# A change to a kernel

A Trainium2 kernel in raw Bass. Each change is traced through the code before it is run; then its result is given, and at the end why.

## The inputs

The reference program's inputs, by name, type and shape:

~~~text
x: float32 [4, 1024, 256]
ctx_1024: float32 [4, 77, 256]
g_xattn: float32 [2]
g_ffn: float32 [2]
L0_xattn_Wq: float32 [256, 256]
L0_xattn_Wk: float32 [256, 256]
L0_xattn_Wv: float32 [256, 256]
L0_xattn_Wo: float32 [256, 256]
L0_xattn_bo: float32 [256]
L0_ffn_w1: float32 [1024, 256]
L0_ffn_b1: float32 [1024]
L0_ffn_w2: float32 [256, 1024]
L0_ffn_b2: float32 [256]
L1_xattn_Wq: float32 [256, 256]
L1_xattn_bq: float32 [256]
L1_xattn_Wk: float32 [256, 256]
L1_xattn_bk: float32 [256]
L1_xattn_Wv: float32 [256, 256]
L1_xattn_bv: float32 [256]
L1_xattn_Wo: float32 [256, 256]
L1_xattn_bo: float32 [256]
L1_ffn_Wr: float32 [8, 256]
L1_ffn_W1: float32 [8, 1024, 256]
L1_ffn_b1: float32 [8, 1024]
L1_ffn_W2: float32 [8, 256, 1024]
L1_ffn_b2: float32 [8, 256]
~~~

## The kernel

This version passes the check below. Parts that the changes do not touch are left out, as marked.

~~~python
import numpy as np
import concourse.bass as bass
from concourse import mybir
from contextlib import ExitStack
F32, F16, BF16 = mybir.dt.float32, mybir.dt.float16, mybir.dt.bfloat16
I32, U16 = mybir.dt.int32, mybir.dt.uint16
ACT, ALU, AX = mybir.ActivationFunctionType, mybir.AluOpType, mybir.AxisListType
P = 128
B, S, D = 4, 1024, 256
NT = B * S // P
TB = S // P
GT = 4
GN = GT * P
NG = NT // GT
KC = D // P
# ... lines 16 to 22 left out
M = 1024
MC = M // P
E, TOPK = 8, 2
# ... lines 26 to 30 left out
WS = 32.0
MAGIC = 1.5 * 2.0 ** 23
HALF, MAGIC_H = 1536.0, MAGIC + 0x6600
LN_EPS, RMS_EPS, Q_EPS = 1e-5, 1e-6, 1e-5
NPB = 4
LATE = 4
# ... lines 37 to 50 left out
def build(nc, x, ctxT, g_att, g_ffn, attn_w, attn_bcol, attn_brow, fw1, fb1, fw2, fb2,
          wr, ew1, eb1, ew2, eb2, c32, c16, ind, selk, count, out):
    es = ExitStack()
    with es:
# ... lines 55 to 57 left out
        def sem(name):
            if name not in sems:
                sems[name] = es.enter_context(nc.semaphore(name))
            return sems[name]
        def after(engine, name, value):
            if not isinstance(value, int) or value > 0:
                engine.wait_ge(sem(name), value)
# ... lines 65 to 76 left out
        mhalf = sb("mhalf", [P, 8], F32)
        warm = sb("warm", [P, 1], F32)
# ... lines 79 to 99 left out
        ps = es.enter_context(nc.psum_tensor("ps", [P, 8, 512], F32))
# ... lines 101 to 161 left out
        w1q = fw.take([KC, M], F16)
# ... lines 163 to 174 left out
        xqT = fr.take([KC, TB * P], F16)
        diag = fr.take([4, P])
        D1 = fr.take([2, TB])
        ID1 = fr.take([2, TB])
        gl = fr.take([4, M])
# ... lines 180 to 244 left out
        lated = nc.dram_tensor("late", (LATE, P, 8 * M), F16, kind="Internal").ap()
# ... lines 246 to 248 left out
        block = es.enter_context(nc.Block())
        S0, PV0, WF, WT = 0, 2, 4, 6
# ... lines 251 to 262 stand in the diff
        def lo_split(n):
            on_pool = SLOTS["pool"]["lo"]
            mine = [m for m in range(NSLOT) if (m in on_pool) == (n in on_pool)]
            return "plo_pool" if n in on_pool else "plo_dve", len(mine), mine.index(n) + 1
        def chunk(e, ch):
            w = (ew1, ew2)[ch // 2]
            return w[e, ch * P:(ch + 1) * P, :] if ch < 2 else w[e, (ch - 2) * 4 * P:(ch - 1) * 4 * P, :].rearrange("(c p) n -> p c n", p=P)
        def load_weights(engine, e, ch):
            w = (ew1, ew2)[ch // 2]
            w = w[e, :, :] if isinstance(e, int) else w[bass.ds(e, 1), :, :].rearrange("a k n -> (a k) n")
            dst = wstg[:, ch, :] if ch < 2 else wstg[:, ch, :].rearrange("p (c n) -> p c n", c=4)
            src = w[ch * P:(ch + 1) * P, :] if ch < 2 else w[(ch - 2) * 4 * P:(ch - 1) * 4 * P, :].rearrange("(c p) n -> p c n", p=P)
            engine.wait_ge(sem("wlo_done"), 4 * e + ch + 1)
            engine.dma_start(dst, src).then_inc(sem(f"w_in{ch}"), 16)
        @block.sync
        def _(sp):
            def load_select(l):
                sp.dma_start(sels[l], selk.bitcast(F16)).then_inc(sem("sel_in"), 16)
            def layer_loads(l):
# ... lines 282 to 286 left out
                if l == 0:
                    sp.dma_start(X[:, 0:GT, :], x[0, 0:GN].rearrange("(t p) d -> p t d", p=P)).then_inc(sem("x_in"), 16)
# ... lines 289 to 300 left out
            def load_late(gi, k):
# ... lines 302 to 304 left out
                sp.dma_start(dst, chunk(E - LATE + k // 4, k % 4)).then_inc(sem(("late_in_even", "late_in_odd")[k % 2]), 16)
# ... lines 306 to 314 left out
            def fetch(n):
                cols = slice(n % 4 * 2 * M, (n % 4 + 1) * 2 * M)
                sp.dma_start(WE[:, E - LATE + n // 4, cols], lated[n // 4, :, cols]).then_inc(sem("late_loaded"), 16)
            layer_loads(0)
            sp.dma_start(X[:, GT:TB, :], x[0, GN:].rearrange("(t p) d -> p t d", p=P)).then_inc(sem("x_in1"), 16)
# ... lines 320 to 326 left out
            for k in range(2, NG):
                load_late(k, k)
                store_late(k - 1, k - 1)
                if k == NG - 2:
                    sp.wait_ge(sem("wq_ready"), 2)
                    sp.dma_start(fb1c, fb1.partition_broadcast(P)).then_inc(sem("fb_in"), 16)
# ... lines 333 to 340 stand in the diff
            sp.wait_ge(sem("h_ps"), NT)
            sp.wait_ge(sem("xb2_ready"), 2 * B)
# ... lines 343 to 355 left out
            for g in range(NG):
                sp.wait_ge(sem("rlo_ready"), g + 1)
                sp.dma_start(rout[:, g * GT:(g + 1) * GT, 0:2 * D], xr[:, g % 2].bitcast(U16)).then_inc(sem(("rows_even", "rows_odd")[g % 2]), 16)
                if g == 1:
                    store_x(NG - 1)
                    sp.dma_start(ladder, count.bitcast(F16).rearrange("p (n i) -> p n i", i=PC)).then_inc(sem("ladder_in"), 16)
                    sp.wait_ge(sem("late_out_even"), 16 * 2 * LATE)
                    sp.wait_ge(sem("late_out_odd"), 16 * 2 * LATE)
# ... lines 364 to 375 left out
        def _(pe):
            T = nc.tensor
            def keys(l, m):
                pe.wait_ge(sem("kv_in"), 16 * KV_DMAS * (l + 1))
                if l:
                    pe.wait_ge(sem("xqT_ready"), 2 * (m + 2))
                for c in range(KC):
                    last = T.matmul(ps[:, KEYB[l][m], 0:B * NK], wraw[:, 1, c, m * P:(m + 1) * P], cxt[:, c, :],
                                    start=c == 0, stop=c == KC - 1)
                last.then_inc(sem("kt_ps"), 1)
# ... lines 386 to 394 stand in the diff
                for k in range(KC):
                    T.matmul(o, cxt[:, k, b * NK:(b + 1) * NK], wraw[:, 2, k, :], start=k == 0, stop=False)
                T.matmul(o, one1[:, 0:NK], bvr, start=False, stop=True).then_inc(sem("v_ps"), 1)
            def select_values(l, b):
                pe.wait_ge(sem("sel_in"), 16 * (l + 1))
                pe.wait_ge(sem("vlo_ready"), B * l + (B if b or l else 3))
                after(pe, "v_ready", KC * (B * l + b))
# ... lines 402 to 420 left out
            def query_jobs(l, i, b, par, first=False):
# ... lines 422 to 425 left out
                def x_lo():
                    pe.wait_ge(sem("xlo_ready"), gi + 1)
                    transposes(WF + 1, xs[1]).then_inc(sem("xT_ps"), 1)
                def query(m):
                    pe.wait_ge(sem("xThi_ready"), gi + 1)
# ... lines 431 to 437 left out
                    T.matmul(ps[:, WF + m, :], WQ[:, 0, 1, cols], xT[:, 1, 1, :], start=False, stop=True).then_inc(sem("q_ps"), 1)
# ... lines 439 to 442 left out
                def max_scores(n, other=False):
                    base_ = OTHER[l] if other and n % 2 else WF
                    def run():
                        t, g = n // KC, n % KC
                        if n == 0:
# ... lines 448 to 450 left out
                            pe.wait_ge(sem("qlo_ready"), KC * (gi + 1))
# ... lines 452 to 465 left out
            def out_jobs(l, i):
                gi = i + NG * l
                def c_hi():
                    pe.wait_ge(sem("chi_ready"), gi + 1)
                    transposes(WT, cs[0]).then_inc(sem("cT_ps"), 1)
# ... lines 471 to 490 left out
            def scores(l, i, b, par, n):
# ... lines 492 to 504 left out
                T.matmul(o, indb[:, g, cols], mxT[:, par, :], start=False, stop=True).then_inc(sem("s_ps"), 1)
# ... lines 506 to 523 left out
            def weight_sums():
                pe.wait_ge(sem("w_sums"), 1)
                pe.wait_ge(sem("att_out"), 2)
                T.matmul(ps[:, 7, 0:2], onef, wsm[:, 0:2], start=True, stop=True).then_inc(sem("w_tot"), 1)
# ... lines 528 to 569 left out
            def attention(l):
                xh, xl, q0, q1, mxs, mt = query_jobs(l, 0, 0, 0, first=True)
                if l == 0:
                    keys(0, 0)
                    keys(0, 1)
                    context_values(0, 0)
# ... lines 576 to 586 stand in the diff
                    for job in (*mxs, mt):
                        job()
                else:
                    context_values(1, 1)
                    mxs[4]()
                    context_values(1, 2)
                    mxs[5]()
                    context_values(1, 3)
# ... lines 595 to 599 left out
                pe.wait_ge(sem("vlo_ready"), B * (l + 1))
                pe.wait_ge(sem("wsplit"), 2 * (l + 1))
                pe.wait_ge(sem("ind_in"), 32)
                scores(l, 0, 0, 0, 0)
                scores(l, 0, 0, 0, 1)
# ... lines 605 to 617 stand in the diff
            def xq_t(b, v):
                pe.wait_ge(sem("z_ready"), 2 * b + v + 1)
                if v:
                    pe.wait_ge(sem("xqT_ready"), 2 * b + 1)
# ... lines 622 to 624 left out
                for c in range(KC):
                    for t in range(GT):
                        last = T.transpose(dst[:, c, t * P:(t + 1) * P], low_halves(y8[:, GT * v + t, c * P:(c + 1) * P]), idf)
                last.then_inc(sem("xqT_ps"), 1)
            def first_bias(k, t):
                after(pe, "gl_ready", k - 1)
# ... lines 631 to 636 stand in the diff
                    if a:
                        pe.wait_ge(sem("xThi_ready"), NG + 1)
# ... lines 639 to 655 stand in the diff
                    dst = ps[:, TQ, :].bitcast(F16)
                    for c in range(MC):
                        last = T.transpose(dst[:, c * P:(c + 1) * P], low_halves(gl[:, t % 4, c * P:(c + 1) * P]), idf)
                    last.then_inc(sem("hqT_ps"), 1)
                def project(k, t):
                    pe.wait_ge(sem("hqT_ready"), k + 2)
                    after(pe, "ffn_out", k - 1)
                    for c in range(MC):
                        last = T.matmul(ps[:, YB[t % 2], 0:D], hqT[:, t % 2, c, :], w2q[:, c, :], start=c == 0, stop=c == MC - 1)
                    last.then_inc(sem("y_ps"), 1)
# ... lines 666 to 672 stand in the diff
                        if t == 1:
                            xq_t(b, 1)
# ... lines 675 to 678 left out
                def behind(k, t, first=False):
                    for name, job in (("transpose", hidden_t), ("project", project)):
                        lag = LAGS[name]
                        if due(t, lag, first):
                            job(k - lag, (t - lag) % TB)
# ... lines 684 to 701 stand in the diff
                assert LAGS["transpose"] == 3
                assert LAGS["project"] == 4
# ... lines 704 to 744 left out
            def experts():
                pe.wait_ge(sem("ex_ready"), 1)
                pe.wait_ge(sem("wlo_done"), 4 * (E - LATE) + 4)
                pe.wait_ge(sem("late_loaded"), 16 * 4 * LATE)
# ... lines 749 to 759 left out
                def hidden(j, par, e):
                    pe.wait_ge(sem("xsT_ready"), j + 2)
                    for q in range(4):
                        pe.wait_ge(sem("gelu_done"), 4 * j + q + 1)
                        for m in (2 * q, 2 * q + 1):
                            n = 0
                            for a, w in ((0, 0), (1, 0), (0, 1)):
                                for c in range(KC):
                                    lw = WE[:, bass.ds(e, 1), a * 2 * M + c * M + m * P:a * 2 * M + c * M + (m + 1) * P].rearrange("p a n -> p (a n)")
                                    last = T.matmul(ps[:, H1 + q, (m % 2) * ST:(m % 2 + 1) * ST], lw, xsT[:, par, w, c, :],
                                                    start=n == 0, stop=n == 5)
                                    n += 1
                        last.then_inc(sem("eh_ps"), 1)
# ... lines 773 to 803 left out
        def _(act):
            A = nc.scalar
            def exp_table():
                A.activation(warm[:], mhalf[:, 0:1], ACT.Exp)
            def keys_hi(l, m):
                act.wait_ge(sem("kv_in"), 16 * KV_DMAS * (l + 1))
                act.wait_ge(sem("kt_ps"), KC * l + m + 1)
                A.activation(KTs[l][:, 0, m, :], ps[:, KEYB[l][m], 0:B * NK], ACT.Identity, bias=bcol[:, 2 + m:3 + m]).then_inc(sem("khi_ready"), 1)
            def values_hi(l, b):
                act.wait_ge(sem("v_ps"), B * l + b + 1)
                A.copy(vss[l][0:NK, b, 0, :], ps[0:NK, VALB[l][b], 0:D]).then_inc(sem("vhi_ready"), 1)
            def weights_hi():
                act.wait_ge(sem("prep_in"), 16 * PREP_DMAS)
                for w, dst in ((0, WQ), (3, WO)):
                    A.mul(dst[:, 0, :, :], wraw[:, w, :, :], WS).then_inc(sem("whi_ready"), 1)
            def more_keys(l, i, n):
                if i == 0 and n == 0:
                    act.wait_ge(sem("kb0_ready"), l + 1)
# ... lines 822 to 829 left out
            def half(l, i, par, front, back):
                gi = i + NG * l
                qp = 1 - par
                def exp(n):
# ... lines 834 to 841 left out
                    A.activation(PT[0:rows, n % 2, :], src, ACT.Exp, scale=HD ** -0.5 / WS).then_inc(sem("p_ready"), 1)
# ... lines 843 to 858 left out
            def late_hi(k, step, q):
                raw = lraw[k // NG][k % 2][:, q * LC:(q + 1) * LC]
                if step == 0:
# ... lines 862 to 864 left out
                    A.mul(raw, raw, WS).then_inc(sem("late_scaled"), 1)
                else:
                    act.wait_ge(sem("late_scaled"), LP * k + q + 1)
                    A.copy(lsplit[k // NG][k % 2][:, 0, q * LC:(q + 1) * LC], raw).then_inc(sem("late_hi"), 1)
            def x_hi(gi):
                act.wait_ge(sem("xT_ps"), 2 * gi + 1)
                A.copy(xT[:, 0, :, :], ps[:, WF, :].bitcast(F16).rearrange("p (c n) -> p c n", c=KC)).then_inc(sem("xThi_ready"), 1)
            def q_hi(gi, par, m):
                act.wait_ge(sem("q_ps"), KC * gi + m + 1)
                A.activation(qT[:, par, 0, m, :], ps[:, WF + m, :], ACT.Identity, bias=bcol[:, m:m + 1]).then_inc(sem("qhi_ready"), 1)
            def m_t(gi, par):
                act.wait_ge(sem("mxT_ps"), gi + 1)
                A.copy(mxT[:, par, :], ps[:, WF, :].bitcast(BF16)[:, 0:GN]).then_inc(sem("mxT_ready"), 1)
            def c_hi(gi):
                act.wait_ge(sem("cT_ps"), 2 * gi + 1)
                A.copy(cT[:, 0, :, :], ps[:, WT, :].bitcast(F16).rearrange("p (c n) -> p c n", c=KC)).then_inc(sem("cThi_ready"), 1)
# ... lines 881 to 883 left out
            def attention(l):
                g0 = NG * l
                if l == 0:
# ... lines 887 to 889 left out
                    values_hi(0, 0)
                    values_hi(0, 1)
                    act.wait_ge(sem("c_in"), 64)
                    A.activation(gsc[:, 2:4], gsr[:, 2:4], ACT.Tanh).then_inc(sem("tanh"), 1)
# ... lines 894 to 903 stand in the diff
                        values_hi(1, b)
                m_t(g0, 0)
                for b in range(B):
                    batch(l, b, first=b == 0, last=b == B - 1)
                for q in range(LP + 1):
                    if q < LP:
                        late_hi(NG * (l + 1) - 1, 0, q)
                    if q:
# ... lines 912 to 917 stand in the diff
            def router_hi(g):
# ... lines 919 to 935 stand in the diff
                def hidden_t(k, t):
                    act.wait_ge(sem("hqT_ps"), k + 1)
                    A.activation(hqT[:, t % 2, :, :], ps[:, 6, :].bitcast(F16).rearrange("p (c n) -> p c n", c=MC), ACT.Copy,
                                 bias=-HALF).then_inc(sem("hqT_ready"), 1)
                def multiple(k, t):
                    act.wait_ge(sem("s2_ready"), k + 1)
                    g = gl[:, t % 4, :]
                    A.activation(g, g, ACT.Copy, bias=MAGIC_H, scale=S2[:, t % 4:t % 4 + 1]).then_inc(sem("zz_ready"), 1)
                def weights(b, ch):
                    act.wait_ge(sem("whi_cast"), 4 * b + ch + 1)
                    A.mul(wstg[:, ch, :], wstg[:, ch, :], WS).then_inc(sem("whi_done"), 1)
# ... lines 947 to 961 stand in the diff
                    lag = LAGS["evacuate"]
                    if due(t, lag, first):
                        hidden_t(k - lag, (t - lag) % TB)
                def multiply(k, t, first=False):
# ... lines 966 to 972 stand in the diff
                evacuate(NT, TB)
# ... lines 974 to 982 stand in the diff
                    act.wait_ge(sem("rxn_ready"), g + 1)
                    after(act, ("rows_even", "rows_odd")[g % 2], 16 * (g // 2))
                    after(act, "rT_ps", 2 * (g - 1))
                    A.copy(xr[:, g % 2, :, 0:D], rxns[g % 2]).then_inc(sem("rhi_ready"), 1)
                def rows_t(g):
                    if g == 1:
                        act.wait_ge(sem("late_out_even"), 16 * 2 * LATE)
                        act.wait_ge(sem("late_out_odd"), 16 * 2 * LATE)
                    for a in range(2):
                        act.wait_ge(sem("rT_ps"), 2 * g + a + 1)
                        A.copy(xrT[g % 2][:, a], ps[:, RT[g % 2] + a, :].bitcast(F16).rearrange("p (c n) -> p c n", c=KC)).then_inc(sem("rT_ready"), 1)
# ... lines 994 to 999 left out
                A.activation(wts[:, 0, :], wts[:, 0, :], ACT.Exp).then_inc(sem("exp_ready"), 1)
                A.activation(warm[:], mhalf[:, 0:1], ACT.Gelu)
            def experts():
                act.wait_ge(sem("ind_in"), 32)
                act.wait_ge(sem("ex_ready"), 1)
                def gelu(j):
                    e = act.value_load(exi[0:1, j:j + 1] if isinstance(j, int) else exi[0:1, bass.ds(j, 1)], min_val=0, max_val=E - 1)
                    for q in range(4):
                        act.wait_ge(sem("eh_ps"), 4 * j + q + 1)
                        act.wait_ge(sem("hlo_ready"), 4 * j + q + 1)
                        for v in range(2):
                            last = A.activation(gel[:, q, v * ST:(v + 1) * ST], ps[:, 1 + q, v * ST:(v + 1) * ST], ACT.Gelu,
                                                bias=b1t[:, bass.ds(e * MC + 2 * q + v, 1)], scale=1.0 / WS)
                        last.then_inc(sem("gelu_done"), 1)
# ... lines 1014 to 1027 left out
        def _(dve):
            V_ = nc.vector
            base = [0, 0]
            def link(ins, wait=after):
# ... lines 1032 to 1045 left out
            def next_keys(m):
                dve.wait_ge(sem("kv_in"), 16 * KV_DMAS * 2)
                dve.wait_ge(sem("kt_ps"), KC + m + 1)
                V_.tensor_scalar(KTs[1][:, 0, m, :], ps[:, KEYB[1][m], 0:B * NK], bcol[:, 2 + m:3 + m], None, ALU.add).then_inc(sem("khi_ready"), 1)
# ... lines 1050 to 1054 left out
            def values_lo(l, b):
                dve.wait_ge(sem("vhi_ready"), B * l + b + 1)
                V_.tensor_tensor(vss[l][0:NK, b, 1, :], ps[0:NK, VALB[l][b], 0:D], vss[l][0:NK, b, 0, :],
                                 ALU.subtract).then_inc(sem("vlo_ready"), 1)
# ... lines 1059 to 1061 left out
            def weights_lo(l, n):
                w, dst = ((0, WQ), (3, WO))[n]
# ... lines 1064 to 1075 stand in the diff
            def masked_values(l, b, gs=range(KC)):
                for g in gs:
# ... lines 1078 to 1084 left out
                               ).then_inc(sem(("xThi_ready", "xTlo_ready")[a]), 1)
# ... lines 1086 to 1106 left out
            def x_lo(gi):
                dve.wait_ge(sem("xT_ps"), 2 * gi + 2)
                V_.tensor_copy(xT[:, 1, :, :], ps[:, WF + 1, :].bitcast(F16).rearrange("p (c n) -> p c n", c=KC)).then_inc(sem("xTlo_ready"), 1)
            def q_lo(gi, par, m):
                dve.wait_ge(sem("qhi_ready"), KC * gi + m + 1)
                V_.scalar_tensor_tensor(qT[:, par, 1, m, :], ps[:, WF + m, :], bcol[:, m:m + 1], qT[:, par, 0, m, :],
                                        ALU.add, ALU.subtract).then_inc(sem("qlo_ready"), 1)
# ... lines 1114 to 1207 left out
            def front(b, part, tiles_=range(TB)):
# ... lines 1209 to 1225 left out
                elif part == "scale":
# ... lines 1227 to 1230 left out
                    V_.reciprocal(ID1[:, b % 2], D1[:, b % 2]).then_inc(sem("d1_ready"), 1)
# ... lines 1232 to 1279 left out
            def batch(l, b, first=False, last=False):
# ... lines 1281 to 1296 left out
                half(l, 2 * b, 0, True, not last, not first, extra, masks.get(0))
                half(l, 2 * b + 1, 1, not last, not last, True, extra, masks.get(1))
            def attention(l):
                if l == 0:
# ... lines 1301 to 1304 left out
                    keys_lo(0, 1)
                    norm(0, 0)
# ... lines 1307 to 1320 stand in the diff
                        maxima(0, n, other=OTHER[0])
                    dve.wait_ge(sem("tanh"), 2)
# ... lines 1323 to 1354 left out
            def ffn():
                def peak(k, t):
                    dve.wait_ge(sem("gl_ready"), k + 1)
# ... lines 1358 to 1372 left out
                def weights(b, ch):
                    dve.wait_ge(sem(f"w_in{ch}"), 16 * (b + 1))
                    c0 = (ch // 2) * 4 * M + (ch % 2) * M
                    V_.tensor_scalar(WE[:, b, c0:c0 + M], wstg[:, ch, :], WS, None, ALU.mult).then_inc(sem("whi_cast"), 1)
# ... lines 1377 to 1382 left out
                def first_weights(n):
                    weights_hi(n)
                    weights_lo(1, n)
# ... lines 1386 to 1389 left out
                            5: lambda: first_weights(1), 6: lambda: first_rows(1)}
                def batch(b, first=False, last=False):
# ... lines 1392 to 1399 stand in the diff
                            next_keys(b - KEYS_IN[0])
                        if last and t in FIRST_AT:
                            FIRST_AT[t]()
                def behind(k, t, b, first=False):
                    lag = LAGS["small"]
                    if due(t, lag, first):
                        small(k - lag, (t - lag) % TB)
                    lag = LAGS["add"]
                    if due(t, lag, first):
                        add(k - lag, (t - lag) % TB, b if t >= lag else b - 1)
                dve.sem_inc(sem("hqT_ready"), 1)
                for b in range(B):
                    batch(b, first=b == 0, last=b == B - 1)
                peak(NT - 1, TB - 1)
                small(NT - 1, TB - 1)
                dve.wait_ge(sem("h_ps"), NT)
                first_keys(1)
                add(NT - 4, TB - 4, B - 1)
                for m in range(KC):
# ... lines 1419 to 1425 stand in the diff
                maxima(NG, 2, other=OTHER[1])
                values_lo(1, 0)
                add(NT - 1, TB - 1, B - 1)
                assert LAGS["add"] == 4
            def router():
# ... lines 1431 to 1436 left out
                dve.wait_ge(sem("late_out_even"), 16 * 2 * LATE)
                dve.wait_ge(sem("late_out_odd"), 16 * 2 * LATE)
# ... lines 1439 to 1582 left out
            V_.memset(mhalf[:], -0.5).then_inc(sem("half_set"), 1)
# ... lines 1584 to 1591 left out
        def _(pool):
# ... lines 1593 to 1614 left out
            def rsqrt(gi):
                hold(pool, "var_ready", gi + 1)
                link(G.tensor_scalar(rstd[:, 0:GT], mv[:, 0:GT, 1], LN_EPS, None, ALU.add))
                G.tensor_tensor(rstd[:, 0:GT], rstd[:, 0:GT], mhalf[:, 0:GT], ALU.pow).then_inc(sem("rstd_ready"), 1)
            def x_lo(gi):
                hold(pool, "xhi_ready", gi + 1)
                G.tensor_tensor(xs[1], xn.rearrange("p t d -> p (t d)"), xs[0], ALU.subtract).then_inc(sem("xlo_ready"), 1)
# ... lines 1622 to 1627 left out
            def scales(b, part):
                var = fmv[:, :, 1]
                if part == 0:
                    hold(pool, "fvar_ready", b + 1)
                    link(G.tensor_scalar(VE, var, LN_EPS, None, ALU.add))
                    G.tensor_tensor(RS_, VE, mhalf[:], ALU.pow).then_inc(sem("frs_ready"), 1)
                else:
# ... lines 1635 to 1638 left out
                    G.tensor_tensor(R2, R2, mhalf[:], ALU.pow).then_inc(sem("frs_ready"), 1)
# ... lines 1640 to 1671 left out
            def router_rsqrt(n, t0, t1):
                pool.wait_ge(sem("rvar_ready"), n + 1)
                link(G.tensor_scalar(rrs[:, t0:t1], rmv[:, t0:t1, 1], LN_EPS, None, ALU.add))
                G.tensor_tensor(rrs[:, t0:t1], rrs[:, t0:t1], mhalf[:, 0:1].to_broadcast([P, t1 - t0]), ALU.pow).then_inc(sem("rrs_ready"), 1)
            def batch(l, b, first=False, last=False):
# ... lines 1677 to 1679 left out
                half(l, 2 * b, 0, not last, not first, extra)
                half(l, 2 * b + 1, 1, not last, True, extra)
            def unscale(k):
                hold(pool, "d1_ready", k // TB + 1)
                after(pool, "h_ps", k - 3)
                G.tensor_scalar(diag[:, k % 4, :], idf, ID1[:, k // TB % 2, k % TB:k % TB + 1], 1.0, ALU.mult, ALU.mult).then_inc(sem("diag_ready"), 1)
            def attention(l):
                pool.wait_ge(sem("half_set"), 1)
                if l == 0:
# ... lines 1689 to 1694 stand in the diff
                x_lo(NG * l + 1)
                for b in range(B):
                    batch(l, b, first=b == 0, last=b == B - 1)
# ... lines 1698 to 1702 left out
            def weights_lo(e, ch):
                hold(pool, "whi_done", 4 * e + ch + 1)
                c0 = (ch // 2) * 4 * M + (ch % 2) * M
                hi, lo = (WE[:, e, c:c + M] if isinstance(e, int) else WE[:, bass.ds(e, 1), c:c + M].rearrange("p a n -> p (a n)")
                          for c in (c0, c0 + 2 * M))
                G.tensor_tensor(lo, wstg[:, ch, :], hi, ALU.subtract).then_inc(sem("wlo_done"), 1)
            def ffn():
                def bias(b, v):
                    pool.wait_ge(sem("fb2_ready"), 1)
                    pool.wait_ge(sem("fnorm_ready"), 2 * b + 2)
                    xb = X[:, b * TB + v * GT:b * TB + (v + 1) * GT, :]
                    G.tensor_tensor(xb, xb, fb2c.unsqueeze(1).to_broadcast([P, GT, D]), ALU.add).then_inc(sem("xb2_ready"), 1)
                def hidden_rsqrt(k, t):
# ... lines 1716 to 1718 left out
                    G.tensor_tensor(RR[:, c], RR[:, c], mhalf[:, 0:1], ALU.pow).then_inc(sem("rr_ready"), 1)
# ... lines 1720 to 1723 left out
                def batch(b, first=False, last=False):
                    for t in range(TB):
                        if not last and t in (1, 2):
                            scales(b + 1, t - 1)
                        hidden_rsqrt(TB * b + t, t)
                        if not last or t < TB - 3:
# ... lines 1730 to 1735 stand in the diff
                            rsqrt(NG)
                        if last and t == 3:
# ... lines 1738 to 1745 stand in the diff
                pool.wait_ge(sem("h_ps"), NT)
                for g in range(KC):
                    keys_lo(1, 0, g)
                weights_lo(E - LATE - 1, 3)
# ... lines 1750 to 1843 left out
~~~

## The check

Each version is built for the chip and then run in the instruction-level simulator with its race detector on. The run must end, and the outputs must be finite and agree with the reference within bounds. A version can fail by a data race, a semaphore race, a deadlock, NaN or inf, wrong values, a read of memory that it has not written, or a refusal by the build. The simulator fills memory that was never written with NaN and refuses most reads of bytes that still belong to an earlier tile.

## Change 1, to the kernel above

~~~diff
--- before.py
+++ after.py
@@ -251,12 +251,12 @@
         def due(t, lag, first):
             return (t >= lag or not first) and t - TB < lag
         NSLOT = KC * NC5
-        WEIGHTS_AT = (1, 4, 6, 7)
+        WEIGHTS_AT = (2, 4, 6, 7), *((1, 4, 6, 7),) * (B - 1)
         SELECT_AT, SELB = (0, 0, 3, 5), (2, 6)
-        KEYB, VALB = ((2, 3), (1, 1)), ((1, 2, 3, 1), (1, 0, 1, 0))
+        KEYB, VALB = ((2, 3), (1, 1)), ((1, 2, 3, 1), (1, 1, 0, 1))
         OTHER = 6, 2
         KEYS_IN = 1, 2
-        HB = (2, 4)
+        HB = (4, 2)
         RT, LGB = (4, 2), 1
         EARLY_ROWS = (NG - 3) * GT
         assert LATE == B and E == 2 * LATE and NG == 2 * LATE
@@ -333,8 +333,10 @@
                     sp.dma_start(fb2c, fb2.partition_broadcast(P)).then_inc(sem("fb_in"), 16)
             store_late(NG - 1, NG - 1)
             sp.wait_ge(sem("att_out"), 2 * NG)
+            for ch in range(4):
+                load_weights(sp, 0, ch)
             layer_loads(1)
-            with sp.Fori(0, E - LATE) as e:
+            with sp.Fori(1, E - LATE) as e:
                 e = sp.snap(e)
                 for ch in range(4):
                     load_weights(sp, e, ch)
@@ -386,9 +388,9 @@
             def context_values(l, b):
                 if l == 0 and b in (1, 2):
                     pe.wait_ge(sem("klo_ready"), b)
-                if b == 3 or l and b == 2:
-                    pe.wait_ge(sem("vlo_ready"), B * l + b - 1)
-                if l and b == 1:
+                if b == 3 or l and b == 1:
+                    pe.wait_ge(sem("vlo_ready"), B * l + (b + 1) // 2)
+                if l and b == 2:
                     pe.wait_ge(sem("ffn_out"), NT)
                 pe.wait_ge(sem("one_set"), 1)
                 o = ps[0:NK, VALB[l][b], 0:D]
@@ -576,11 +578,11 @@
                     context_values(0, 1)
                     pe.wait_ge(sem("c_in"), 64)
                     xh()
+                    context_values(0, 2)
                     xl()
                     pe.wait_ge(sem("wsplit"), 1)
                     q0()
                     q1()
-                    context_values(0, 2)
                     context_values(0, 3)
                     select_values(0, 0)
                     pe.wait_ge(sem("kb0_ready"), 1)
@@ -605,13 +607,18 @@
                 for b in range(B):
                     batch(l, b, first=b == 0, last=b == B - 1)
                 c_hi, c_lo, p0, p1 = out_jobs(l, NG - 1)
-                c_hi()
                 if l == 0:
                     xq_t(0, 0)
                     pe.wait_ge(sem("wq_ready"), 2)
                     pe.wait_ge(sem("fb_in"), 32)
                     first_bias(0, 0)
+                    hidden(0, 0)
+                c_hi()
+                if l == 0:
+                    first_bias(1, 1)
                 c_lo()
+                if l == 0:
+                    hidden(0, 1)
                 p0()
                 p1()
             TQ, YB = 6, (7, 0)
@@ -631,6 +638,14 @@
                 pe.wait_ge(sem("diag_ready"), k + 1)
                 for h in range(2):
                     T.matmul(ps[:, HB[t % 2] + h, :], diag[:, t % 4, :], fb1c[:, h * 512:(h + 1) * 512], start=True, stop=False)
+            def hidden(b, t):
+                if t % GT == 0:
+                    pe.wait_ge(sem("xqT_ready"), 2 * b + t // GT + 1)
+                for h in range(2):
+                    for c in range(KC):
+                        last = T.matmul(ps[:, HB[t % 2] + h, :], xqT[:, c, t * P:(t + 1) * P],
+                                        w1q[:, c, h * 512:(h + 1) * 512], start=False, stop=c == KC - 1)
+                last.then_inc(sem("h_ps"), 1)
             def ffn():
                 def first_rows(a):
                     pe.wait_ge(sem(("xhi_ready", "xlo_ready")[a]), NG + 1)
@@ -639,17 +654,6 @@
                     else:
                         pe.wait_ge(sem("xqT_ready"), 2 * B)
                     transposes(1, xs[a]).then_inc(sem("xT_ps"), 1)
-                def hidden(b, t):
-                    k = TB * b + t
-                    if k:
-                        first_bias(k, t)
-                    if t % GT == 0:
-                        pe.wait_ge(sem("xqT_ready"), 2 * b + t // GT + 1)
-                    for h in range(2):
-                        for c in range(KC):
-                            last = T.matmul(ps[:, HB[t % 2] + h, :], xqT[:, c, t * P:(t + 1) * P],
-                                            w1q[:, c, h * 512:(h + 1) * 512], start=False, stop=c == KC - 1)
-                    last.then_inc(sem("h_ps"), 1)
                 def hidden_t(k, t):
                     pe.wait_ge(sem("zz_ready"), k + 1)
                     pe.wait_ge(sem("hqT_ready"), k + 1)
@@ -666,7 +670,9 @@
                 def batch(b, first=False, last=False):
                     for t in range(TB):
                         k = TB * b + t
-                        hidden(b, t)
+                        if k > 1:
+                            first_bias(k, t)
+                            hidden(b, t)
                         if not last and t == TB - 1:
                             xq_t(b + 1, 0)
                         behind(k, t, first)
@@ -684,18 +690,19 @@
                 for b in range(B):
                     batch(b, first=b == 0, last=b == B - 1)
                 q0, q1, mxs = query_jobs(1, 0, 0, 0, first=True)[2:5]
-                pe.wait_ge(sem("gl_ready"), NT)
+                pe.wait_ge(sem("gl_ready"), NT - 1)
                 pe.wait_ge(sem("wsplit"), 3)
                 q0()
                 q1()
                 behind(NT, TB)
+                context_values(1, 0)
                 behind(NT + 1, TB + 1)
                 hidden_t(NT - 1, TB - 1)
                 pe.wait_ge(sem("kb0_ready"), 2)
                 mxs[0]()
+                pe.wait_ge(sem("gl_ready"), NT)
                 mxs[1]()
                 project(NT - 2, TB - 2)
-                context_values(1, 0)
                 mxs[2]()
                 project(NT - 1, TB - 1)
                 mxs[3]()
@@ -894,10 +901,10 @@
                     A.activation(gsc[:, 4:6], gsr[:, 0:2], ACT.Tanh).then_inc(sem("tanh"), 1)
                     weights_hi()
                     x_hi(0)
+                    values_hi(0, 2)
                     act.wait_ge(sem("bq_ready"), 1)
                     q_hi(0, 0, 0)
                     q_hi(0, 0, 1)
-                    values_hi(0, 2)
                     values_hi(0, 3)
                 else:
                     for b in range(1, B):
@@ -912,6 +919,10 @@
                         late_hi(NG * (l + 1) - 1, 1, q - 1)
                 if l:
                     router_hi(0)
+                else:
+                    xq_copy(0, 0)
+                    A.activation(warm[:], mhalf[:, 0:1], ACT.Gelu)
+                    gelu(0, 0)
                 c_hi(NG * (l + 1) - 1)
                 if l:
                     router_hi(1)
@@ -919,17 +930,18 @@
                 act.wait_ge(sem("rxn_ready"), g + 1)
                 act.wait_ge(sem("late_lo"), LP * (2 * NG - 1 + g))
                 A.copy(xr[:, g, :, 0:D], rxns[0]).then_inc(sem("rhi_ready"), 1)
+            def xq_copy(b, v):
+                act.wait_ge(sem("xqT_ps"), 2 * b + v + 1)
+                A.activation(xqT[:, :, v * GN:(v + 1) * GN], ps[:, 1, :].bitcast(F16).rearrange("p (c n) -> p c n", c=KC), ACT.Copy,
+                             bias=-HALF).then_inc(sem("xqT_ready"), 1)
+            def gelu(k, t):
+                act.wait_ge(sem("h_ps"), k + 1)
+                after(act, "hqT_ps", k - 3)
+                h = HB[t % 2]
+                A.activation(gl[:, t % 4, :].rearrange("p (a n) -> p a n", a=2), ps[:, h:h + 2, :], ACT.Gelu,
+                             scale=D1[:, k // TB % 2, t:t + 1]).then_inc(sem("gl_ready"), 1)
             def ffn():
-                def xq_copy(b, v):
-                    act.wait_ge(sem("xqT_ps"), 2 * b + v + 1)
-                    A.activation(xqT[:, :, v * GN:(v + 1) * GN], ps[:, 1, :].bitcast(F16).rearrange("p (c n) -> p c n", c=KC), ACT.Copy,
-                                 bias=-HALF).then_inc(sem("xqT_ready"), 1)
-                def gelu(k, t):
-                    act.wait_ge(sem("h_ps"), k + 1)
-                    after(act, "hqT_ps", k - 3)
-                    h = HB[t % 2]
-                    A.activation(gl[:, t % 4, :].rearrange("p (a n) -> p a n", a=2), ps[:, h:h + 2, :], ACT.Gelu,
-                                 scale=D1[:, k // TB % 2, t:t + 1]).then_inc(sem("gl_ready"), 1)
+                def square(k, t):
                     act.wait_ge(sem("gl_ready"), k + 1)
                     A.activation(fsq, gl[:, t % 4, :], ACT.Square, scale=M ** -0.5,
                                  accum_out=MS[:, t % 4:t % 4 + 1]).then_inc(sem("ms_ready"), 1)
@@ -947,15 +959,17 @@
                 def batch(b, first=False, last=False):
                     for t in range(TB):
                         k = TB * b + t
-                        gelu(k, t)
+                        if k:
+                            gelu(k, t)
+                        square(k, t)
                         if not last and t == TB - 1:
                             xq_copy(b + 1, 0)
                         multiply(k, t, first)
                         evacuate(k, t, first)
-                        if t - 1 in WEIGHTS_AT:
-                            weights(b, WEIGHTS_AT.index(t - 1))
+                        if t - 1 in WEIGHTS_AT[b]:
+                            weights(b, WEIGHTS_AT[b].index(t - 1))
                         if t == 0 and b:
-                            weights(b - 1, len(WEIGHTS_AT) - 1)
+                            weights(b - 1, 3)
                         if t == 1:
                             xq_copy(b, 1)
                 def evacuate(k, t, first=False):
@@ -966,7 +980,6 @@
                     lag = LAGS["multiple"]
                     if due(t, lag, first):
                         multiple(k - lag, (t - lag) % TB)
-                xq_copy(0, 0)
                 for b in range(B):
                     batch(b, first=b == 0, last=b == B - 1)
                 multiply(NT, TB)
@@ -974,9 +987,9 @@
                 multiply(NT + 1, TB + 1)
                 evacuate(NT + 1, TB + 1)
                 evacuate(NT + 2, TB + 2)
+                values_hi(1, 0)
                 exp_table()
-                values_hi(1, 0)
-                weights(B - 1, len(WEIGHTS_AT) - 1)
+                weights(B - 1, 3)
                 assert LAGS["multiple"] == 2 and LAGS["evacuate"] == 3
             def router():
                 def row_hi(g):
@@ -1064,12 +1077,13 @@
                 dve.wait_ge(sem("whi_ready"), 2 * l + n + 1)
                 V_.scalar_tensor_tensor(dst[:, 1, :, :], wraw[:, w, :, :], WS, dst[:, 0, :, :],
                                         ALU.mult, ALU.subtract).then_inc(sem("wsplit"), 1)
-            def first_keys(l):
-                for g in range(KC):
+            def first_keys(l, gs=range(KC)):
+                for g in gs:
                     last = V_.tensor_tensor(KB[:, 0, 0, g, :].rearrange("p (h k) -> p h k", k=NK),
                                             KTs[l][:, 0, g, 0:NK].unsqueeze(1).to_broadcast([P, HG, NK]),
                                             maskk.unsqueeze(2).to_broadcast([P, HG, NK]), ALU.mult)
-                last.then_inc(sem("kb0_ready"), 1)
+                if gs[-1] == KC - 1:
+                    last.then_inc(sem("kb0_ready"), 1)
             def ones():
                 dst = V.rearrange("p b n (j v) -> p (b n j) v", v=VW)[:, :, HD].rearrange("p (a n) -> p a n", a=B * KC)
                 V_.tensor_copy(dst, maskone.unsqueeze(1).to_broadcast([P, B * KC, 6 * NC5]))
@@ -1307,14 +1321,15 @@
                     values_lo(0, 0)
                     values_lo(0, 1)
                     dve.wait_ge(sem("c_in"), 64)
-                    first_keys(0)
+                    weights_lo(0, 0)
+                    first_keys(0, (0,))
+                    x_lo(0)
+                    first_keys(0, (1,))
+                    values_lo(0, 2)
+                    weights_lo(0, 1)
                     ones()
-                    weights_lo(0, 0)
-                    x_lo(0)
-                    weights_lo(0, 1)
                     q_lo(0, 0, 0)
                     q_lo(0, 0, 1)
-                    values_lo(0, 2)
                     values_lo(0, 3)
                     zero_maxima(0)
                     for n in range(KC * GT):
@@ -1392,8 +1407,8 @@
                     for t in range(TB):
                         k = TB * b + t
                         behind(k, t, b, first)
-                        if t in WEIGHTS_AT and not (last and t == WEIGHTS_AT[-1]):
-                            weights(b, WEIGHTS_AT.index(t))
+                        if t in WEIGHTS_AT[b] and not (last and t == WEIGHTS_AT[b][-1]):
+                            weights(b, WEIGHTS_AT[b].index(t))
                         for part, of in () if last else FRONT_AT.get(t, ()):
                             front(b + 1, part, of)
                         if b in KEYS_IN and t == 4:
@@ -1419,7 +1434,7 @@
                     first_query(m)
                     q_lo(NG, 0, m)
                 add(NT - 3, TB - 3, B - 1)
-                weights(B - 1, len(WEIGHTS_AT) - 1)
+                weights(B - 1, 3)
                 maxima(NG, 0, other=OTHER[1])
                 maxima(NG, 1, other=OTHER[1])
                 add(NT - 2, TB - 2, B - 1)
@@ -1689,6 +1704,7 @@
                     rsqrt(0)
                     x_lo(0)
                     pool.wait_ge(sem("c_in"), 64)
+                    pool.wait_ge(sem("qlo_ready"), KC)
                     for g in range(KC):
                         keys_lo(0, 0, g)
                 rsqrt(NG * l + 1)
@@ -1730,6 +1746,8 @@
                             unscale(TB * b + t + 3)
                         if t or b:
                             output_factor(TB * b + t - 1, (t - 1) % TB)
+                        if first and t in (1, 2):
+                            bias(0, t - 1)
                         if not last and t in (4, 6):
                             bias(b + 1, t // 5)
                         if last and t == 1:
@@ -1738,8 +1756,6 @@
                             x_lo(NG)
                         if t % 2 and (t > 1 or not first):
                             weights_lo(b if t > 1 else b - 1, t // 2 - 1 if t > 1 else 3)
-                bias(0, 0)
-                bias(0, 1)
                 for b in range(B):
                     batch(b, first=b == 0, last=b == B - 1)
                 output_factor(NT - 1, TB - 1)
~~~

### Trace

1. Inventory, in diff order.
- `WEIGHTS_AT` becomes a tuple of B tuples. `VALB[1]` goes (1,0,1,0) to (1,1,0,1). `HB` goes (2,4) to (4,2).
- SP: expert 0's four loads (`w_in0..3`, `wlo_done`) precede `layer_loads(1)`; the `Fori` starts at 1.
- PE `context_values`: other waits per b (banks 0, 1).
- PE attention start: `context_values(0,2)` (bank 3) moves between `xh` and `xl`.
- PE attention end, l=0: `xq_t`, `first_bias(0,0)` and `hidden(0,0)` precede `c_hi`; `first_bias(1,1)` precedes `c_lo`; `hidden(0,1)` precedes `p0`. `hidden` moves out of `ffn` without its bias call.
- PE ffn tail: `gl_ready` waits NT-1, then NT; `context_values(1,0)` is earlier.
- ACT: `values_hi(0,2)` earlier; `xq_copy(0,0)`, a Gelu warm-up and `gelu(0,0)` before `c_hi`; `square` split out; `values_hi(1,0)` before `exp_table`.
- DVE: `first_keys` split; prologue reordered; weights indexed per b.
- Pool: waits `qlo_ready` KC; `bias(0,0)` and `bias(0,1)` move into batch 0.

2. `(2, 4, 6, 7), *((1, 4, 6, 7),) * (B - 1)`: the star takes the whole product, giving four tuples. For b=0, DVE runs chunk 0 at t=2, ACT at t=3 (`t - 1 in WEIGHTS_AT[b]`), Pool `weights_lo(0,0)` at t=3. Later chunks: DVE 4, 6, 7; ACT 5, 7, then t=0 of the next batch with index 3; Pool 5, 7, then t=1. For b=3, DVE skips t=7 and does index 3 after the loop, ACT too. Every `whi_cast` precedes its `whi_done`, with no back edge.

3. SP loads. e=0 waits `wlo_done` 1..4 and the loop continues at 5, so `w_in` counts still match 16*(b+1). Could SP stick before `layer_loads(1)`? Pool's `weights_lo(0,ch)` needs the load first, so the first four increments come from elsewhere; `4 * (E - LATE) + 4` in `experts` confirms four extra. Their site is left out. Nothing printed makes them need layer 1's loads.

4. Layer 0 start. PE `context_values(0,2)` waits `klo_ready` 2, which DVE gives in `keys_lo(0,1)` before `norm(0,0)`; bank 3 is then free of keys. ACT: `weights_hi`, `x_hi(0)` (`xT_ps` 1, before ctx 2 on PE), `values_hi(0,2)` (`v_ps` 3). DVE: `weights_lo(0,0)` gives `wsplit` 1 for WQ, key half 0, `x_lo` (`xT_ps` 2), key half 1 with `kb0_ready`, `values_lo(0,2)` (`vhi_ready` 3), `weights_lo(0,1)`, ones, `q_lo`. PE reaches q0 needing `wsplit` 1 and x parts: all available. `select_values(0,0)` needs `vlo_ready` 3, given before `q_lo`. No cycle.

5. `first_keys`: `gs[-1] == KC - 1` is false for (0,), true for (1,) and for `range(KC)`. One increment per layer, on the later DVE instruction. The Trainium skill's ScalarE/VectorE/GpSimdE queues are strict FIFO, as its PSUM page says, and the first write was already covered only by the last one's increment; now more DVE operations lie between.

6. Pool waits `qlo_ready` 2 before `keys_lo(0,0,g)`. Does `q_lo` need that Pool work? Its chain is `qhi_ready`, `q_ps`, `wsplit`, `xlo_ready` (Pool `x_lo(0)`, before the wait) and `bq_ready`. Pool's layer-0 prologue is fully printed and has no bq producer, so this closes unless `keys_lo` makes it; its body is left out and the name speaks against that.

7. PE attention end. `xq_t(0,0)` writes bank 1, once a score bank: the last value products, earlier in PE order, waited on `plo_pool`, whose Pool producer had waited on `p_ready`, so the exps have read it. `first_bias(0,0)` writes banks 4, 5. Can out projections live there? Before the change `hidden(0,1)` went to 4, 5 right after `p0`/`p1` with `gl_ready` wait 0, so a projection there would have raced; WF was last used for queries, maxima and `mxT`, read before the last scores. `first_bias(1,1)` writes 2, 3 after `c_hi`'s `chi_ready`, as the old first bias did.

8. Cycle test: PE `hidden(0,0)` waits `xqT_ready` 1; ACT gives it from `xq_copy(0,0)` on `xqT_ps` 1, before its own `c_hi`. `gelu(0,0)` waits `h_ps` 1, issued before PE `c_hi`. ACT then waits `cT_ps`. `z_ready` was already needed before `c_lo`. `diag_ready` 2 comes from unscale(1), whose `h_ps` wait is vacuous; its Pool position is left out.

9. gelu operands: D1 is ordered through `d1_ready`, `diag_ready`, `h_ps`. Does `gl` (16 KiB from `fr`) or `xqT` alias `cs`, `cT` or other buffers still live? Formerly `gl` was written after `p1` issued and `xqT` after PE `c_hi`; both are now earlier. The arena's layout is left out, so this remains the largest unseen risk.

10. ffn trips. k=0, 1: no bias or hidden again. k=2: `first_bias` waits `gl_ready` 1, freeing 4, 5. k=3: `gl_ready` 2, freeing 2, 3. ACT skips `gelu` at k=0 only; `square(0)` waits `gl_ready` 1. Pool `unscale(4)` waits `h_ps` 1, after `first_bias(0,0)` read diag slot 0.

11. ffn tail. Tile 30 is even: banks 4, 5. `gl_ready` 31 frees them for q0, q1. Tile 31 holds 2, 3; `mxs[0]` goes to WF, and `mxs[1]` (OTHER 2) comes after `gl_ready` 32. `hidden_t` uses 6, projections 7 and 0. Correct.

12. Layer 1 values. b=0 in bank 1: its last use was `transposes(1, xs[1])`, drained by `xTlo_ready`; q0/q1 read the low part of xT first, though that exact wait is left out. b=1, bank 1: `vlo_ready` 4+1=5, b=0 evacuated. b=2, bank 0: `ffn_out` 32 covers project(31). b=3, bank 1: `vlo_ready` 6. For l=0, b=3 waits 2 as before. DVE gives value 5 after maxima 2, whose PE job precedes project(31), so no cycle. ACT `values_hi(1,0)` needs `v_ps` 5, issued before `hidden_t(31)`.

13. Pool bias. `bias(0,0)` falls after `output_factor(0)` at t=1, `bias(0,1)` at t=2. DVE `add(0)` comes at t=4. Pool up to t=2 needs statistics of k≤2 and scales for batch 1, already needed before `hidden_rsqrt(2)`. Even were the add's wait (left out) only transitive, `hidden_rsqrt(3)` follows both biases and its square root feeds small(3), which runs before `add(0)`. SP's final `xb2_ready` 2*B still totals 8.

14. Names: `hidden`, `gelu` and `xq_copy` are in engine scope; `experts` defines its own `hidden` and `gelu` locally. The new warm-up repeats a form already used, on ACT in SBUF.

15. Weighing: bank swaps, value bank reuse and count shifts all match their waits. The riskiest new access is `gelu(0,0)` writing `gl` before `c_hi`; `h_ps` orders its inputs, while possible aliasing is unseen. A data race there would be the likeliest failure. The forecast is a pass.

Verdict before the run: it passes the check (chance of passing: 76 in 100).

### Result

The version passed the check. It also gave the right result on a Trainium2 chip.

## Why change 1 passed

A near version failed with a data race:

~~~text
PsumBankConflict: PSUM bank conflict (core 0): PE WRITE(ps) and the earlier Activation READ(ps) both use PSUM bank 4, partitions 0-31, and nothing orders them: the earlier instruction is Activation instruction #449 and engine PE is only synchronized with Activation instructions through #448.
Prior Instruction I-8897 : ACT Activation wait:S[hqT_ps]>=28 out=[dt.float32@WE_set+21024:[[32768, 128], [1, 1024]]] in=[dt.float32@ps_set+2048:[[4096, 128], [1, 1024]], 0, dt.float32@WE_set+17935:[[32768, 128], [1, 1]], 0] func=ActivationFunctionType.Gelu  update:S[gl_ready]++1
[cut]
~~~

From that version to this one (the hunks that bear on the fault; 15 others are left out):

~~~diff
--- before.py
+++ after.py
@@ -252,10 +252,10 @@
             return (t >= lag or not first) and t - TB < lag
         NSLOT = KC * NC5
-        WEIGHTS_AT = (1, 4, 6, 7)
+        WEIGHTS_AT = (2, 4, 6, 7), *((1, 4, 6, 7),) * (B - 1)
         SELECT_AT, SELB = (0, 0, 3, 5), (2, 6)
         KEYB, VALB = ((2, 3), (1, 1)), ((1, 2, 3, 1), (1, 1, 0, 1))
         OTHER = 6, 2
         KEYS_IN = 1, 2
-        HB = (2, 4)
+        HB = (4, 2)
         RT, LGB = (4, 2), 1
         EARLY_ROWS = (NG - 3) * GT
~~~

The riskiest place is the ffn tail. `pe.wait_ge(sem("gl_ready"), NT - 1)` lets PE start `q0()` and `q1()`, which write `ps[:, WF + m, :]`, banks 4 and 5, after only 31 gelus. That leaves `gelu` of k = 31 possibly still reading.

The line that makes this sound is `HB = (4, 2)`. Tile 31 has t = 7, so its hidden values lie in banks 2 and 3. Tile 30 lies in banks 4 and 5, which `gl_ready` 31 frees. `mxs[1]()` writes from bank 2 (`OTHER[1]`), and `pe.wait_ge(sem("gl_ready"), NT)` stands before it.

The near version had `HB = (2, 4)`. None of the hunks printed as bearing on the fault edits these waits, and the message shows PE not synchronized with this last gelu, so it had the shortened one as well. Its message names an Activation read waiting `hqT_ps` >= 28, which is k - 3 for k = 31. The read starts at `ps_set+2048`, that is 4 x 512, bank 4. The PE writer is not named; it is likely `q0()`.

The rule comes from the message and the Trainium skill's PSUM page: two engines on one bank and quadrant must be ordered. The kernel before the change was protected by waiting `gl_ready` NT.

The trace in hindsight. The forecast was right. Step 11 decided it: tile 30 in banks 4 and 5, tile 31 in 2 and 3, `gl_ready` 31 before `q0`, 32 before `mxs[1]`. Step 15 nevertheless named `gelu(0,0)` and possible aliasing of `gl` as riskiest, while the near version failed at step 11's place. Steps 3, 6, 7, 8, 9, 12 and 13 leaned on left-out lines: the first `wlo_done` increments, `keys_lo`, projection banks, `unscale(1)`'s place, the arena layout, the `xTlo_ready` wait, and the `small` lag. The passing run settles in the simulator that no reported race or hang comes from them.

To carry over. When a wait before a PSUM reuse is shortened by one tile, work out from the tile's parity which banks the still unfinished last tile reads, and check that the next writer's banks belong to the tile already finished.
